# A change to a kernel

A Trainium2 kernel in Tile. Each change is traced through the code before it is run; then its result is given, and at the end why.

## The inputs

The reference program's inputs, by name, type and shape:

~~~text
x: float32 [4, 128, 96, 96]
L0_conv_in_proj_w: float32 [512, 32]
L0_conv_in_proj_b: float32 [512]
L0_conv_dw_w: float32 [256, 1, 5]
L0_conv_ssm_in_w: float32 [32, 256]
L0_conv_ssm_delta_w: float32 [32, 256]
L0_conv_ssm_delta_b: float32 [32]
L0_conv_ssm_b_w: float32 [32, 256]
L0_conv_ssm_b_b: float32 [32]
L0_conv_ssm_c_w: float32 [32, 256]
L0_conv_ssm_c_b: float32 [32]
L0_conv_ssm_d: float32 [32]
L0_conv_ssm_out_w: float32 [256, 32]
L0_conv_mix_w: float32 [256, 64]
L0_conv_mix_b: float32 [256]
L0_conv_out_proj_w: float32 [128, 256]
L0_conv_out_proj_b: float32 [128]
L0_conv_fuse_w: float32 [128, 512]
L0_conv_fuse_b: float32 [128]
~~~

## The kernel

This version passes the check below.

~~~python
from contextlib import ExitStack
import concourse.bass as bass
import concourse.tile as tile
from concourse import mybir
from concourse._compat import with_exitstack
from concourse.masks import make_identity
F32 = mybir.dt.float32
AF = mybir.ActivationFunctionType
ALU = mybir.AluOpType
P = 128
B, DIM, HH, WW = 4, 128, 96, 96
L = HH * WW
HID, MH, K = 256, 32, 5
GN_GROUPS, GN_EPS = 32, 1e-5
DMIN, DMAX = 0.999, 0.9999
PAD = K // 2
R = 4
LN = 16
NS = HH // LN
N = LN * WW // R
M = WW // R
LAG = 12
UB = 8
@with_exitstack
def conv_preact_kernel(
    ctx: ExitStack,
    tc: tile.TileContext,
    xr: bass.AP,
    xs: bass.AP,
    in_wT: bass.AP,
    in_b: bass.AP,
    dw_v: bass.AP,
    dw_c: bass.AP,
    proj_wT: bass.AP,
    proj_b: bass.AP,
    ssm_d: bass.AP,
    ssm_out_wT: bass.AP,
    mix_w: bass.AP,
    mix_b: bass.AP,
    out_w: bass.AP,
    out_b: bass.AP,
    fuse_wT: bass.AP,
    fuse_b: bass.AP,
    out: bass.AP,
):
    nc = tc.nc
    wp = ctx.enter_context(tc.tile_pool(name="weights", bufs=1))
    big = ctx.enter_context(tc.tile_pool(name="big", bufs=1))
    sp = ctx.enter_context(tc.tile_pool(name="stats", bufs=2))
    ps = ctx.enter_context(tc.tile_pool(name="psum", bufs=1, space=bass.MemoryType.PSUM))
    acc = big.tile([P, HH, R, M], F32, name="acc")
    accf = acc.rearrange("p h r m -> p (h r m)")
    x_in = [big.tile([P, R, N + 1], F32, name=f"x_in{s}") for s in range(2)]
    phases = [
        (b, order, dirs)
        for b in range(B)
        for order, dirs in (("V", ((0, 2), (1, 3))), ("H", ((2, 0), (3, 1))))
    ]
    units = []
    for ph, (b, order, dirs) in enumerate(phases):
        for st in range(NS):
            for p in range(R):
                for s in range(2):
                    units.append(
                        {
                            "b": b,
                            "order": order,
                            "lay": dirs[s][0],
                            "dir": dirs[s][1],
                            "st": st,
                            "step": ph * NS + st,
                            "p": p,
                            "s": s,
                            "k": 2 * p + s,
                            "id": f"{ph}_{st}_{p}_{s}",
                        }
                    )
    NU = len(units)
    def psx(name):
        return ps.tile([P, 512], F32, tag="x", bufs=5, name=name)
    gmean = wp.tile([P, P], F32, name="gmean")
    per = DIM // GN_GROUPS
    nc.gpsimd.memset(gmean, 1.0 / per)
    for base, step, mult in ((0, -per, 1), (per - 1, per, -1)):
        nc.gpsimd.affine_select(
            out=gmean,
            in_=gmean,
            compare_op=ALU.is_ge,
            fill=0.0,
            base=base,
            pattern=[[step, GN_GROUPS], [0, per]],
            channel_multiplier=mult,
        )
    gmask = wp.tile([P, 4], F32, name="gmask")
    nc.gpsimd.memset(gmask, 1.0)
    for base, step, mult in ((0, -MH, 1), (MH - 1, MH, -1)):
        nc.gpsimd.affine_select(
            out=gmask,
            in_=gmask,
            compare_op=ALU.is_ge,
            fill=0.0,
            base=base,
            pattern=[[step, 4]],
            channel_multiplier=mult,
        )
    eps = wp.tile([P, 1], F32, name="eps")
    nc.gpsimd.memset(eps, GN_EPS)
    SC = 384
    NSC = L // SC
    stats = {}
    def stats_of(b):
        if b not in stats:
            stats[b] = sp.tile([P, NSC, 6], F32, tag="bn", name=f"bn_{b}")
        return stats[b]
    def stats_finish(b):
        mv = sp.tile([P, 2], F32, tag="mv", name=f"mv_{b}")
        nc.vector.bn_aggr(mv, stats[b].rearrange("p c s -> p (c s)"))
        yield
        pm = psx(f"pm_{b}")
        nc.tensor.matmul(pm[:, 0:1], gmean, mv[:, 0:1], start=True, stop=True)
        norm = sp.tile([P, 2], F32, tag="norm", name=f"norm_{b}")
        nc.vector.tensor_copy(norm[:, 0:1], pm[:, 0:1])
        dev = sp.tile([P, 1], F32, tag="dev", name=f"dev_{b}")
        nc.vector.tensor_sub(dev, mv[:, 0:1], norm[:, 0:1])
        ex = sp.tile([P, 1], F32, tag="ex", name=f"ex_{b}")
        nc.vector.scalar_tensor_tensor(ex, dev, dev, mv[:, 1:2], ALU.mult, ALU.add)
        gm4 = sp.tile([P, 4], F32, tag="gm4", name=f"gm4_{b}")
        nc.vector.tensor_scalar_mul(gm4, gmask, norm[:, 0:1])
        yield
        pv = psx(f"pv_{b}")
        nc.tensor.matmul(pv[:, 0:1], gmean, ex, start=True, stop=True)
        std = sp.tile([P, 1], F32, tag="std", name=f"std_{b}")
        nc.scalar.activation(std, pv[:, 0:1], AF.Sqrt, bias=eps)
        nc.vector.reciprocal(norm[:, 1:2], std)
        wn = sp.tile([P, P], F32, tag="wn", name=f"wn_{b}")
        nc.vector.tensor_scalar_mul(wn, w_in, norm[:, 1:2])
        yield
        pb = psx(f"pbn_{b}")
        nc.tensor.matmul(pb[:, 0:4], wn, gm4, start=True, stop=True)
        bn = sp.tile([P, 4], F32, tag="bnorm", name=f"bnorm_{b}")
        nc.vector.tensor_sub(bn, b_in, pb[:, 0:4])
        nc.vector.tensor_scalar_mul(bn[:, 2:4], bn[:, 2:4], 0.5)
        bs = sp.tile([P, 2, 4], F32, tag="bsilu", name=f"bsilu_{b}")
        for q in range(R):
            for g in range(4):
                nc.gpsimd.tensor_copy(
                    bs[32 * q : 32 * q + 32, :, g], bn[32 * g : 32 * g + 32, 0:2]
                )
        stats[b] = (wn, bn, bs)
    b0 = phases[0][0]
    for c in range(NSC):
        part = accf[:, bass.ts(c, SC)]
        nc.sync.dma_start(part, xr[b0, :, bass.ts(c, SC)])
        nc.vector.bn_stats(stats_of(b0)[:, c, :], part)
    def load_front(step, s):
        if step * UB < NU:
            un = units[step * UB + s]
            nc.sync.dma_start(
                x_in[s][0:64, :, :],
                xs[un["b"], un["lay"], 0:64, :, bass.ds(un["st"] * N, N + 1)],
            )
    def gate_at(un):
        return (un["p"] + PAD) % R, (un["p"] + PAD) // R
    def load_gate(i):
        if i < NU:
            un = units[i]
            q, _ = gate_at(un)
            nc.sync.dma_start(
                x_in[un["s"]][64:P, q, :],
                xs[un["b"], un["lay"], 64:P, q, bass.ds(un["st"] * N, N + 1)],
            )
    for s in range(2):
        load_front(0, s)
    for i in range(UB):
        load_gate(i)
    def load(src, shape, name, pool=wp):
        t = pool.tile(shape, F32, tag=name, name=name)
        nc.scalar.dma_start(t, src)
        return t
    w_in = load(in_wT, [P, P], "w_in")
    b_in = load(in_b, [P, 4], "b_in")
    w_tap = load(dw_c, [P, K], "w_tap")
    w_proj = load(proj_wT, [P, 2, 4 * MH], "w_proj")
    b_proj = load(proj_b, [P, 2], "b_proj")
    d_sb = load(ssm_d, [P, 1], "d_sb")
    w_so = load(ssm_out_wT, [P, HID], "w_so")
    nc.vector.tensor_scalar_mul(b_proj[64:P, 0:1], b_proj[64:P, 0:1], 0.5)
    nc.vector.tensor_scalar_mul(
        w_proj[:, :, 2 * MH : 3 * MH], w_proj[:, :, 2 * MH : 3 * MH], 0.5
    )
    band = wp.tile([P, 2, R, 2, 4, 32], F32, name="band")
    w_fin = wp.tile([P, 4, 2, P], F32, name="w_fin")
    b_fin = wp.tile([P, 1], F32, name="b_fin")
    with tc.tile_pool(name="prep", bufs=1) as pp:
        w_dw = load(dw_v, [P, 2, 4, 8], "w_dw", pp)
        id32 = pp.tile([P, 32], F32, name="id32")
        ident = pp.tile([P, P], F32, name="ident")
        make_identity(nc, ident)
        for q in range(R):
            r = slice(32 * q, 32 * q + 32)
            nc.gpsimd.tensor_copy(id32[r, :], ident[r, r])
        for j in range(2):
            for p in range(R):
                for k in range(2):
                    for g in range(4):
                        m = R * k - p + R - 1
                        nc.gpsimd.tensor_scalar_mul(
                            band[:, j, p, k, g, :], id32, w_dw[:, j, g, m : m + 1]
                        )
        w_out = load(out_w, [P, HID], "w_out", pp)
        w_fuse = load(fuse_wT, [P, 4, P], "w_fuse", pp)
        b_mix = load(mix_b, [P, 2], "b_mix", pp)
        b_out = load(out_b, [P, 1], "b_out", pp)
        b_fuse = load(fuse_b, [P, 1], "b_fuse", pp)
        w_mix = pp.tile([P, 2, P], F32, name="w_mix")
        nc.gpsimd.memset(w_mix, 0.0)
        gm = HID // 4
        for g in range(4):
            r = (g % 2) * gm
            nc.scalar.dma_start(
                w_mix[r : r + gm, g // 2, r : r + gm], mix_w[g * gm : (g + 1) * gm, :]
            )
        w_of = pp.tile([P, 4, 2, P], F32, name="w_of")
        for d in range(4):
            for j in range(2):
                pt = psx(f"pof_{d}_{j}")
                nc.tensor.matmul(
                    pt[:, :P], w_out[:, bass.ts(j, P)], w_fuse[:, d, :], start=True, stop=True
                )
                nc.scalar.copy(w_of[:, d, j, :], pt[:, :P])
        for d in range(4):
            for j in range(2):
                pt = psx(f"pfin_{d}_{j}")
                nc.tensor.matmul(
                    pt[:, :P], w_mix[:, j, :], w_of[:, d, j, :], start=True, stop=True
                )
                nc.scalar.mul(w_fin[:, d, j, :], pt[:, :P], 0.5)
        pb = psx("pb")
        terms = [(w_of[:, d, j, :], b_mix[:, j : j + 1]) for d in range(4) for j in range(2)]
        terms += [(w_fuse[:, d, :], b_out) for d in range(4)]
        for i, (lhsT, rhs) in enumerate(terms):
            nc.tensor.matmul(
                pb[:, 0:1], lhsT, rhs, start=(i == 0), stop=(i == len(terms) - 1)
            )
        nc.vector.tensor_add(b_fin, pb[:, 0:1], b_fuse)
    wk = ctx.enter_context(tc.tile_pool(name="work", bufs=2))
    def stats_chunk(b, c):
        t = wk.tile([P, SC], F32, tag="xs", name=f"xs_{b}_{c}")
        nc.sync.dma_start(t, xr[b, :, bass.ts(c, SC)])
        nc.vector.bn_stats(stats_of(b)[:, c, :], t)
    def mm(o, col, lhsT, rhs, start, stop):
        r = slice(32 * col, 32 * col + 32)
        nc.tensor.matmul(o[r, : rhs.shape[-1]], lhsT, rhs, start=start, stop=stop,
                         skip_group_check=True)
    def by_taps(s, j):
        return s == 0 and j == 1
    sils = {}
    def rows(i, bi):
        front = gate = None
        if i is not None:
            step, k = divmod(i, UB)
            s, g = divmod(k, 4)
            un = units[step * UB + s]
            wn, bn, bsil = stats[un["b"]]
            if g == 0:
                sils[step, s] = wk.tile(
                    [P, 2, 4, N + 1], F32, tag=f"sil{s}", name=f"sil_{step}_{s}"
                )
            sil = sils[step, s]
            pf = [psx(f"pf_{i}_{j}") for j in range(2)]
            front = (un, wn, bsil, s, g, sil, pf)
        if bi is not None:
            bu = units[bi]
            gwn, gbn, _ = stats[bu["b"]]
            pg = [psx(f"pg_{bu['id']}_{j}") for j in range(2)]
            gate = (bu, gwn, gbn, pg)
        for c in range(4):
            if front:
                for j in range(2):
                    r = slice(32 * j, 32 * j + 32)
                    m, q = (c, g) if by_taps(s, j) else (g, c)
                    mm(pf[j], c, wn[r, 32 * m : 32 * m + 32], x_in[s][r, q, :], True, True)
            if gate:
                q, off = gate_at(bu)
                for j in range(2):
                    r = slice(64 + 32 * j, 96 + 32 * j)
                    mm(pg[j], c, gwn[r, 32 * c : 32 * c + 32],
                       x_in[bu["s"]][r, q, off : off + N], True, True)
        if gate:
            pz = ps.tile([P, 2, 512], F32, tag="z", name=f"pz_{bu['id']}")
            z = scans[bu["step"]][1]
            for c in range(4):
                for j in range(2):
                    r = slice(64 * j + 32 * bu["s"], 64 * j + 32 * bu["s"] + 32)
                    mm(pz[:, j, :], c, w_so[r, 128 * j + 32 * c : 128 * j + 32 * c + 32],
                       z[r, bu["p"], :], True, True)
        if gate:
            gv = wk.tile([P, 2, N], F32, tag="gv", name=f"gv_{bu['id']}")
            for j in range(2):
                nc.scalar.activation(
                    gv[:, j, :], pg[j][:, :N], AF.Tanh, bias=gbn[:, 2 + j : 3 + j], scale=0.5
                )
            load_gate(bi + UB)
            nc.vector.tensor_add(pz[:, :, :N], pz[:, :, :N], bu["u"])
            nc.vector.scalar_tensor_tensor(gv, gv, 1.0, pz[:, :, :N], ALU.add, ALU.mult)
            bu["v"] = gv
        if front:
            for j in range(2):
                nc.scalar.activation(
                    sil[:, j, g, :],
                    pf[j][:, : N + 1],
                    AF.Silu,
                    bias=bn[:, j : j + 1] if by_taps(s, j) else bsil[:, j, g : g + 1],
                )
            if g == 3:
                for j in range(2):
                    if un["st"] == 0:
                        r = (slice(0, P), slice(0, 2)) if by_taps(s, j) else (slice(0, 64), slice(0, 4))
                        nc.gpsimd.memset(sil[r[0], j, r[1], 0:1], 0.0)
                    if un["st"] == NS - 1:
                        r = (slice(0, P), slice(2, 4)) if by_taps(s, j) else (slice(64, P), slice(0, 4))
                        nc.gpsimd.memset(sil[r[0], j, r[1], N : N + 1], 0.0)
                load_front(step + 1, s)
    def conv(un, j):
        sil = sils[un["step"], un["s"]]
        pc = psx(f"pc_{un['id']}_{j}")
        for k in range(2):
            for g in range(4):
                mm(pc, g, band[:, j, un["p"], k, g, :], sil[:, j, g, k : k + N], k == 0, k == 1)
        nc.scalar.copy(un["u"][:, j, :], pc[:, :N])
    def new_u(un):
        un["u"] = wk.tile([P, 2, N], F32, tag="u", bufs=LAG + 1, name=f"u_{un['id']}")
    def taps(un, ks):
        sil, j = sils[un["step"], un["s"]], 1
        if 0 in ks:
            un["pt"] = psx(f"pt_{un['id']}")
        for k in ks:
            off, q = divmod(un["p"] + k, R)
            src, part = sil[:, j, q, off : off + N], un["pt"][:, :N]
            if k == 0:
                nc.scalar.activation(part, src, AF.Copy, scale=w_tap[:, 0:1])
            else:
                nc.vector.scalar_tensor_tensor(
                    un["u"][:, j, :] if k == K - 1 else part,
                    src,
                    w_tap[:, k : k + 1],
                    part,
                    ALU.mult,
                    ALU.add,
                )
    scans = {}
    qb, qc, qa, qs = (slice(MH * i, MH * (i + 1)) for i in range(4))
    def proj(i, which):
        un = units[i]
        step, p = un["step"], un["p"]
        if step not in scans:
            scans[step] = [
                wk.tile([P, N, R], F32, tag="t0", name=f"t0_{step}").rearrange("p n r -> p r n"),
                wk.tile([P, R, N], F32, tag="t1", name=f"t1_{step}"),
            ]
        ta, tb = scans[step]
        pp = ps.tile([P, 512], F32, tag="p", name=f"pp_{un['id']}_{which}")
        cols = (qb, qb, qa, qa) if which == 0 else (qc, qc, qs, qs)
        for j in range(2):
            for c in range(4):
                mm(pp, c, w_proj[:, j, cols[c]], units[i + c % 2]["u"][:, j, :], j == 0, j == 1)
        if which == 0:
            nc.scalar.activation(ta[:, p, :], pp[:, :N], AF.Tanh, bias=b_proj[:, 0:1])
            a = ta[64:P, p, :]
            half = (DMAX - DMIN) / 2
            nc.gpsimd.tensor_scalar(a, a, half, DMIN + half, ALU.mult, ALU.add)
            nc.gpsimd.tensor_scalar(a, a, 0.9999, 0.0001, ALU.min, ALU.max)
        else:
            nc.scalar.activation(
                tb[0:64, p, :], pp[0:64, :N], AF.Tanh, bias=b_proj[0:64, 1:2]
            )
            nc.scalar.activation(tb[64:P, p, :], pp[64:P, :N], AF.Copy, scale=d_sb[64:P, :])
            un["pp"] = pp
    def products(i):
        un = units[i]
        (ta, tb), p, pp = scans[un["step"]], un["p"], un["pp"]
        nc.vector.tensor_mul(ta[0:64, p, :], pp[64:P, :N], ta[0:64, p, :])
    def scan(step, part):
        ta = scans[step][0]
        seq = ta.rearrange("p r n -> p (n r)")
        r = bass.ts(part, R * N // 2)
        if part:
            init = ta[0:64, R - 1, N // 2 - 1 : N // 2]
        elif units[step * UB]["st"] == 0:
            init = 0.0
        else:
            init = scans[step - 1][0][0:64, R - 1, N - 1 : N]
        nc.vector.tensor_tensor_scan(
            seq[0:64, r], seq[64:P, r], seq[0:64, r], init, ALU.mult, ALU.add
        )
    def outputs(step, p):
        ta, tb = scans[step]
        nc.vector.tensor_mul(tb[0:64, p, :], tb[0:64, p, :], ta[0:64, p, :])
        nc.vector.tensor_add(tb[64:P, p, :], tb[0:64, p, :], tb[64:P, p, :])
        nc.gpsimd.tensor_copy(tb[0:64, p, :], tb[64:P, p, :])
    def accumulate(bu):
        b, s, p, st = bu["b"], bu["s"], bu["p"], bu["st"]
        py = psx(f"py_{bu['id']}")
        for j in range(2):
            for c in range(4):
                mm(py, c, w_fin[:, bu["dir"], j, 32 * c : 32 * c + 32], bu["v"][:, j, :],
                   j == 0, j == 1)
        y = py[:, :N]
        if s:
            y, p, st = y[:, ::-1], R - 1 - p, NS - 1 - st
        if bu["order"] == "V":
            part = acc.rearrange("p (m q) r c -> p m q r c", q=R)[
                :, :, p, :, bass.ds(st * LN // R, LN // R)
            ]
            y = y.rearrange("p (c r m) -> p m r c", r=R, m=M)
            nc.vector.tensor_add(part, y, part)
            return
        part = acc[:, bass.ts(st, LN), p, :]
        y = y.rearrange("p (h m) -> p h m", m=M)
        if s == 0:
            nc.vector.scalar_tensor_tensor(part, y, b_fin, part, ALU.add, ALU.add)
        else:
            nc.vector.tensor_add(part, y, part)
        if bu["st"] >= NS // 2 and bu["p"] == R - 1:
            r = bass.ts(st, LN * WW)
            nc.sync.dma_start(out[b, :, r], accf[:, r])
            if b + 1 < B:
                nc.sync.dma_start(accf[:, r], xr[b + 1, :, r])
    later = []
    def unit(t):
        bi, k = t - LAG, t % UB
        un = units[t] if t < NU else None
        if t % 2 and 0 <= t - 3 < NU:
            products(t - 3)
        if t % 2 and 0 <= t - 11 < NU:
            d = units[t - 11]
            outputs(d["step"], d["p"])
        if un and k % 2 == 0:
            taps(un, range(1, K))
        rows(t + UB if t + UB < NU else None, bi if 0 <= bi < NU else None)
        if un:
            conv(un, 0)
            if k % 2:
                conv(un, 1)
        if 0 <= bi - 1 < NU:
            accumulate(units[bi - 1])
        if later:
            next(later[0], None)
        if un and un["order"] == "V" and k % 2 == 0 and un["b"] + 1 < B:
            stats_chunk(un["b"] + 1, (un["st"] * UB + k) // 2)
            if un["st"] == NS - 1 and k == UB - 2:
                later[:] = [stats_finish(un["b"] + 1)]
        if k in (1, 2) and 0 <= t // UB - 1 < NU // UB:
            scan(t // UB - 1, k - 1)
        if k % 2 and un:
            proj(t - 1, 0)
        elif k % 2 == 0 and 2 <= t <= NU:
            proj(t - 2, 1)
        if t + 1 < NU:
            new_u(units[t + 1])
            if k % 2:
                taps(units[t + 1], [0])
    for _ in stats_finish(b0):
        pass
    for i in range(UB):
        rows(i, None)
    new_u(units[0])
    taps(units[0], [0])
    with tc.manual_schedule(
        engines={nc.tensor.engine, nc.vector.engine, nc.scalar.engine, nc.gpsimd.engine}
    ):
        for t in range(NU + LAG + 1):
            unit(t)
_NAMES = [
    "xr", "xs", "in_wT", "in_b", "dw_v", "dw_c", "proj_wT", "proj_b", "ssm_d", "ssm_out_wT",
    "mix_w", "mix_b", "out_w", "out_b", "fuse_wT", "fuse_b",
]
def kernel(**inputs):
    import numpy as np
    import concourse.bacc as bacc
    from concourse.bass_utils import run_bass_kernel_spmd
    v = {k.removeprefix("L0_conv_"): np.asarray(a) for k, a in inputs.items()}
    x = v["x"]
    def halves(wT):
        return wT.reshape(2, P, -1).transpose(1, 0, 2)
    seq_h = x.reshape(B, DIM, L)
    seq_v = x.transpose(0, 1, 3, 2).reshape(B, DIM, L)
    seqs = np.stack([seq_v, seq_v[:, :, ::-1], seq_h, seq_h[:, :, ::-1]], axis=1)
    seqs = np.pad(seqs, ((0, 0), (0, 0), (0, 0), (PAD, PAD)))
    dw = np.pad(v["dw_w"].reshape(2, 4, 32, K), ((0, 0), (0, 0), (0, 0), (R - 1, R)))
    bb, cb, db = v["ssm_b_b"], v["ssm_c_b"], v["ssm_delta_b"]
    laid = {
        "xr": x.reshape(B, DIM, HH, M, R).transpose(0, 1, 2, 4, 3).reshape(B, DIM, L),
        "xs": seqs.reshape(B, 4, DIM, L // R + 1, R).transpose(0, 1, 2, 4, 3),
        "in_wT": v["in_proj_w"].reshape(4, P, 32).transpose(0, 2, 1).reshape(P, P),
        "in_b": v["in_proj_b"].reshape(4, P).T,
        "dw_v": np.stack([dw[..., q : q + 8] for q in range(R)])
        .transpose(0, 3, 1, 2, 4)
        .reshape(P, 2, 4, 8),
        "dw_c": v["dw_w"].reshape(HID, K)[P:],
        "proj_wT": halves(
            np.concatenate(
                [v["ssm_b_w"], v["ssm_c_w"], v["ssm_delta_w"], v["ssm_in_w"]], axis=0
            ).T
        ),
        "proj_b": np.stack(
            [np.concatenate([bb, bb, db, db]), np.concatenate([cb, cb, cb, cb])], axis=1
        ),
        "ssm_d": np.tile(v["ssm_d"], 4).reshape(P, 1),
        "ssm_out_wT": np.tile(v["ssm_out_w"].T, (4, 1)),
        "mix_w": v["mix_w"],
        "mix_b": v["mix_b"].reshape(2, P).T,
        "out_w": v["out_proj_w"],
        "out_b": v["out_proj_b"].reshape(P, 1),
        "fuse_wT": v["fuse_w"].reshape(DIM, 4, DIM).transpose(2, 1, 0),
        "fuse_b": v["fuse_b"].reshape(P, 1),
    }
    nc = bacc.Bacc("TRN2", target_bir_lowering=False, num_devices=1)
    arrays, args = {}, []
    for name in _NAMES:
        a = np.ascontiguousarray(laid[name])
        arrays[f"in_{name}"] = a
        args.append(
            nc.dram_tensor(
                f"in_{name}", a.shape, mybir.dt.from_np(a.dtype), kind="ExternalInput"
            ).ap()
        )
    res = nc.dram_tensor("out_0", (B, DIM, L), F32, kind="ExternalOutput").ap()
    with tile.TileContext(nc) as tc:
        conv_preact_kernel(tc, *args, res)
    r = run_bass_kernel_spmd(nc, [arrays], core_ids=[0])
    y = r.results[0]["out_0"].reshape(B, DIM, HH, R, M)
    return np.ascontiguousarray(y.transpose(0, 1, 2, 4, 3)).reshape(B, DIM, HH, WW)
~~~

## The check

Each version is built for the chip and then run in the instruction-level simulator with its race detector on. The run must end, and the outputs must be finite and agree with the reference within bounds. A version can fail by a data race, a semaphore race, a deadlock, NaN or inf, wrong values, a read of memory that it has not written, or a refusal by the build. The simulator fills memory that was never written with NaN and refuses most reads of bytes that still belong to an earlier tile. Tile gives a tile its slot at its first write; tiles of one tag take their slots in the order in which the code first writes them, while other ready work may be reordered; a deadlock over slots is found when the kernel is built.

## Change 1, to the kernel above

~~~diff
--- before.py
+++ after.py
@@ -19,7 +19,7 @@
 NS = HH // LN
 N = LN * WW // R
 M = WW // R
-LAG = 12
+LAG = 6
 UB = 8
 @with_exitstack
 def conv_preact_kernel(
@@ -76,8 +76,11 @@
                         }
                     )
     NU = len(units)
-    def psx(name):
-        return ps.tile([P, 512], F32, tag="x", bufs=5, name=name)
+    psum = ps.tile([P, 8, 512], F32, name="psum")
+    GATE, FRONT, CONV_R, Y_F, SMALL = (0, 1), (2, 3), (0, 1), 2, 3
+    SSM, PROJ, Y_R, CONV_F = (4, 6), (5, 4), 6, 7
+    def bank(i):
+        return psum[:, i, :]
     gmean = wp.tile([P, P], F32, name="gmean")
     per = DIM // GN_GROUPS
     nc.gpsimd.memset(gmean, 1.0 / per)
@@ -116,7 +119,7 @@
         mv = sp.tile([P, 2], F32, tag="mv", name=f"mv_{b}")
         nc.vector.bn_aggr(mv, stats[b].rearrange("p c s -> p (c s)"))
         yield
-        pm = psx(f"pm_{b}")
+        pm = bank(SMALL)
         nc.tensor.matmul(pm[:, 0:1], gmean, mv[:, 0:1], start=True, stop=True)
         norm = sp.tile([P, 2], F32, tag="norm", name=f"norm_{b}")
         nc.vector.tensor_copy(norm[:, 0:1], pm[:, 0:1])
@@ -127,7 +130,7 @@
         gm4 = sp.tile([P, 4], F32, tag="gm4", name=f"gm4_{b}")
         nc.vector.tensor_scalar_mul(gm4, gmask, norm[:, 0:1])
         yield
-        pv = psx(f"pv_{b}")
+        pv = bank(SMALL)
         nc.tensor.matmul(pv[:, 0:1], gmean, ex, start=True, stop=True)
         std = sp.tile([P, 1], F32, tag="std", name=f"std_{b}")
         nc.scalar.activation(std, pv[:, 0:1], AF.Sqrt, bias=eps)
@@ -135,7 +138,7 @@
         wn = sp.tile([P, P], F32, tag="wn", name=f"wn_{b}")
         nc.vector.tensor_scalar_mul(wn, w_in, norm[:, 1:2])
         yield
-        pb = psx(f"pbn_{b}")
+        pb = bank(SMALL)
         nc.tensor.matmul(pb[:, 0:4], wn, gm4, start=True, stop=True)
         bn = sp.tile([P, 4], F32, tag="bnorm", name=f"bnorm_{b}")
         nc.vector.tensor_sub(bn, b_in, pb[:, 0:4])
@@ -223,19 +226,19 @@
         w_of = pp.tile([P, 4, 2, P], F32, name="w_of")
         for d in range(4):
             for j in range(2):
-                pt = psx(f"pof_{d}_{j}")
+                pt = bank(2 * (d % 4) + j)
                 nc.tensor.matmul(
                     pt[:, :P], w_out[:, bass.ts(j, P)], w_fuse[:, d, :], start=True, stop=True
                 )
                 nc.scalar.copy(w_of[:, d, j, :], pt[:, :P])
         for d in range(4):
             for j in range(2):
-                pt = psx(f"pfin_{d}_{j}")
+                pt = bank(2 * (d % 4) + j)
                 nc.tensor.matmul(
                     pt[:, :P], w_mix[:, j, :], w_of[:, d, j, :], start=True, stop=True
                 )
                 nc.scalar.mul(w_fin[:, d, j, :], pt[:, :P], 0.5)
-        pb = psx("pb")
+        pb = bank(0)
         terms = [(w_of[:, d, j, :], b_mix[:, j : j + 1]) for d in range(4) for j in range(2)]
         terms += [(w_fuse[:, d, :], b_out) for d in range(4)]
         for i, (lhsT, rhs) in enumerate(terms):
@@ -255,8 +258,7 @@
     def by_taps(s, j):
         return s == 0 and j == 1
     sils = {}
-    def rows(i, bi):
-        front = gate = None
+    def rows(i, bi, front_banks=FRONT):
         if i is not None:
             step, k = divmod(i, UB)
             s, g = divmod(k, 4)
@@ -267,86 +269,83 @@
                     [P, 2, 4, N + 1], F32, tag=f"sil{s}", name=f"sil_{step}_{s}"
                 )
             sil = sils[step, s]
-            pf = [psx(f"pf_{i}_{j}") for j in range(2)]
-            front = (un, wn, bsil, s, g, sil, pf)
         if bi is not None:
             bu = units[bi]
             gwn, gbn, _ = stats[bu["b"]]
-            pg = [psx(f"pg_{bu['id']}_{j}") for j in range(2)]
-            gate = (bu, gwn, gbn, pg)
+            gq, off = gate_at(bu)
         for c in range(4):
-            if front:
-                for j in range(2):
+            for j in range(2):
+                if i is not None:
                     r = slice(32 * j, 32 * j + 32)
                     m, q = (c, g) if by_taps(s, j) else (g, c)
-                    mm(pf[j], c, wn[r, 32 * m : 32 * m + 32], x_in[s][r, q, :], True, True)
-            if gate:
-                q, off = gate_at(bu)
-                for j in range(2):
+                    mm(bank(front_banks[j]), c, wn[r, 32 * m : 32 * m + 32], x_in[s][r, q, :],
+                       True, True)
+                if bi is not None:
                     r = slice(64 + 32 * j, 96 + 32 * j)
-                    mm(pg[j], c, gwn[r, 32 * c : 32 * c + 32],
-                       x_in[bu["s"]][r, q, off : off + N], True, True)
-        if gate:
-            pz = ps.tile([P, 2, 512], F32, tag="z", name=f"pz_{bu['id']}")
-            z = scans[bu["step"]][1]
-            for c in range(4):
-                for j in range(2):
-                    r = slice(64 * j + 32 * bu["s"], 64 * j + 32 * bu["s"] + 32)
-                    mm(pz[:, j, :], c, w_so[r, 128 * j + 32 * c : 128 * j + 32 * c + 32],
-                       z[r, bu["p"], :], True, True)
-        if gate:
+                    mm(bank(GATE[j]), c, gwn[r, 32 * c : 32 * c + 32],
+                       x_in[bu["s"]][r, gq, off : off + N], True, True)
+        if bi is not None:
             gv = wk.tile([P, 2, N], F32, tag="gv", name=f"gv_{bu['id']}")
             for j in range(2):
                 nc.scalar.activation(
-                    gv[:, j, :], pg[j][:, :N], AF.Tanh, bias=gbn[:, 2 + j : 3 + j], scale=0.5
+                    gv[:, j, :],
+                    bank(GATE[j])[:, :N],
+                    AF.Tanh,
+                    bias=gbn[:, 2 + j : 3 + j],
+                    scale=0.5,
                 )
             load_gate(bi + UB)
-            nc.vector.tensor_add(pz[:, :, :N], pz[:, :, :N], bu["u"])
-            nc.vector.scalar_tensor_tensor(gv, gv, 1.0, pz[:, :, :N], ALU.add, ALU.mult)
             bu["v"] = gv
-        if front:
+        if i is not None:
             for j in range(2):
                 nc.scalar.activation(
                     sil[:, j, g, :],
-                    pf[j][:, : N + 1],
+                    bank(front_banks[j])[:, : N + 1],
                     AF.Silu,
                     bias=bn[:, j : j + 1] if by_taps(s, j) else bsil[:, j, g : g + 1],
                 )
             if g == 3:
                 for j in range(2):
+                    tap = by_taps(s, j)
                     if un["st"] == 0:
-                        r = (slice(0, P), slice(0, 2)) if by_taps(s, j) else (slice(0, 64), slice(0, 4))
-                        nc.gpsimd.memset(sil[r[0], j, r[1], 0:1], 0.0)
+                        r, q = (slice(0, P), slice(0, 2)) if tap else (slice(0, 64), slice(0, 4))
+                        nc.gpsimd.memset(sil[r, j, q, 0:1], 0.0)
                     if un["st"] == NS - 1:
-                        r = (slice(0, P), slice(2, 4)) if by_taps(s, j) else (slice(64, P), slice(0, 4))
-                        nc.gpsimd.memset(sil[r[0], j, r[1], N : N + 1], 0.0)
+                        r, q = (slice(0, P), slice(2, 4)) if tap else (slice(64, P), slice(0, 4))
+                        nc.gpsimd.memset(sil[r, j, q, N : N + 1], 0.0)
                 load_front(step + 1, s)
+    def ssm_out(bi):
+        pair = units[bi], units[bi + 1]
+        z, p = scans[pair[0]["step"]][1], pair[0]["p"]
+        for c in range(4):
+            for s in range(2):
+                for j in range(2):
+                    r = slice(64 * j + 32 * s, 64 * j + 32 * s + 32)
+                    mm(bank(SSM[s] + j), c, w_so[r, 128 * j + 32 * c : 128 * j + 32 * c + 32],
+                       z[r, p, :], True, True)
+        for s, bu in enumerate(pair):
+            pz, gv = psum[:, SSM[s] : SSM[s] + 2, :N], bu["v"]
+            nc.vector.tensor_add(pz, pz, bu["u"])
+            nc.vector.scalar_tensor_tensor(gv, gv, 1.0, pz, ALU.add, ALU.mult)
     def conv(un, j):
         sil = sils[un["step"], un["s"]]
-        pc = psx(f"pc_{un['id']}_{j}")
+        pc = bank(CONV_R[j] if un["s"] else CONV_F)
         for k in range(2):
             for g in range(4):
                 mm(pc, g, band[:, j, un["p"], k, g, :], sil[:, j, g, k : k + N], k == 0, k == 1)
         nc.scalar.copy(un["u"][:, j, :], pc[:, :N])
     def new_u(un):
-        un["u"] = wk.tile([P, 2, N], F32, tag="u", bufs=LAG + 1, name=f"u_{un['id']}")
+        un["u"] = wk.tile([P, 2, N], F32, tag="u", bufs=2 * LAG + 2, name=f"u_{un['id']}")
     def taps(un, ks):
         sil, j = sils[un["step"], un["s"]], 1
-        if 0 in ks:
-            un["pt"] = psx(f"pt_{un['id']}")
         for k in ks:
             off, q = divmod(un["p"] + k, R)
-            src, part = sil[:, j, q, off : off + N], un["pt"][:, :N]
+            src, part = sil[:, j, q, off : off + N], un["u"][:, j, :]
             if k == 0:
                 nc.scalar.activation(part, src, AF.Copy, scale=w_tap[:, 0:1])
             else:
                 nc.vector.scalar_tensor_tensor(
-                    un["u"][:, j, :] if k == K - 1 else part,
-                    src,
-                    w_tap[:, k : k + 1],
-                    part,
-                    ALU.mult,
-                    ALU.add,
+                    part, src, w_tap[:, k : k + 1], part, ALU.mult, ALU.add
                 )
     scans = {}
     qb, qc, qa, qs = (slice(MH * i, MH * (i + 1)) for i in range(4))
@@ -356,30 +355,28 @@
         if step not in scans:
             scans[step] = [
                 wk.tile([P, N, R], F32, tag="t0", name=f"t0_{step}").rearrange("p n r -> p r n"),
-                wk.tile([P, R, N], F32, tag="t1", name=f"t1_{step}"),
+                wk.tile([P, R, N], F32, tag="t1", bufs=3, name=f"t1_{step}"),
             ]
         ta, tb = scans[step]
-        pp = ps.tile([P, 512], F32, tag="p", name=f"pp_{un['id']}_{which}")
+        pp = bank(PROJ[which])
         cols = (qb, qb, qa, qa) if which == 0 else (qc, qc, qs, qs)
         for j in range(2):
             for c in range(4):
                 mm(pp, c, w_proj[:, j, cols[c]], units[i + c % 2]["u"][:, j, :], j == 0, j == 1)
-        if which == 0:
-            nc.scalar.activation(ta[:, p, :], pp[:, :N], AF.Tanh, bias=b_proj[:, 0:1])
-            a = ta[64:P, p, :]
-            half = (DMAX - DMIN) / 2
-            nc.gpsimd.tensor_scalar(a, a, half, DMIN + half, ALU.mult, ALU.add)
-            nc.gpsimd.tensor_scalar(a, a, 0.9999, 0.0001, ALU.min, ALU.max)
-        else:
+        if which == 1:
             nc.scalar.activation(
                 tb[0:64, p, :], pp[0:64, :N], AF.Tanh, bias=b_proj[0:64, 1:2]
             )
             nc.scalar.activation(tb[64:P, p, :], pp[64:P, :N], AF.Copy, scale=d_sb[64:P, :])
-            un["pp"] = pp
-    def products(i):
+    def inputs(i):
         un = units[i]
-        (ta, tb), p, pp = scans[un["step"]], un["p"], un["pp"]
-        nc.vector.tensor_mul(ta[0:64, p, :], pp[64:P, :N], ta[0:64, p, :])
+        ta, p = scans[un["step"]][0], un["p"]
+        nc.scalar.activation(ta[:, p, :], bank(PROJ[0])[:, :N], AF.Tanh, bias=b_proj[:, 0:1])
+        a = ta[64:P, p, :]
+        half = (DMAX - DMIN) / 2
+        nc.gpsimd.tensor_scalar(a, a, half, DMIN + half, ALU.mult, ALU.add)
+        nc.gpsimd.tensor_scalar(a, a, 0.9999, 0.0001, ALU.min, ALU.max)
+        nc.vector.tensor_mul(ta[0:64, p, :], bank(PROJ[1])[64:P, :N], ta[0:64, p, :])
     def scan(step, part):
         ta = scans[step][0]
         seq = ta.rearrange("p r n -> p (n r)")
@@ -395,12 +392,12 @@
         )
     def outputs(step, p):
         ta, tb = scans[step]
-        nc.vector.tensor_mul(tb[0:64, p, :], tb[0:64, p, :], ta[0:64, p, :])
-        nc.vector.tensor_add(tb[64:P, p, :], tb[0:64, p, :], tb[64:P, p, :])
+        nc.gpsimd.tensor_mul(ta[64:P, p, :], tb[0:64, p, :], ta[0:64, p, :])
+        nc.gpsimd.tensor_add(tb[64:P, p, :], ta[64:P, p, :], tb[64:P, p, :])
         nc.gpsimd.tensor_copy(tb[0:64, p, :], tb[64:P, p, :])
     def accumulate(bu):
         b, s, p, st = bu["b"], bu["s"], bu["p"], bu["st"]
-        py = psx(f"py_{bu['id']}")
+        py = bank(Y_R if s else Y_F)
         for j in range(2):
             for c in range(4):
                 mm(py, c, w_fin[:, bu["dir"], j, 32 * c : 32 * c + 32], bu["v"][:, j, :],
@@ -427,50 +424,58 @@
             if b + 1 < B:
                 nc.sync.dma_start(accf[:, r], xr[b + 1, :, r])
     later = []
-    def unit(t):
-        bi, k = t - LAG, t % UB
-        un = units[t] if t < NU else None
-        if t % 2 and 0 <= t - 3 < NU:
-            products(t - 3)
-        if t % 2 and 0 <= t - 11 < NU:
-            d = units[t - 11]
+    def pair(t):
+        i, k, bi = 2 * t, t % R, 2 * (t - LAG)
+        conv_here = i < NU
+        front = i + UB if i + UB < NU else None
+        back = 0 <= bi < NU
+        if 0 <= i - 2 < NU:
+            inputs(i - 2)
+        rows(front, bi if back else None)
+        if 0 <= bi - 2 < NU:
+            accumulate(units[bi - 1])
+        if conv_here:
+            conv(units[i], 0)
+        if k < 2 and 0 <= t // R - 1 < NU // UB:
+            scan(t // R - 1, k)
+        if 0 <= i - 10 < NU:
+            d = units[i - 10]
             outputs(d["step"], d["p"])
-        if un and k % 2 == 0:
-            taps(un, range(1, K))
-        rows(t + UB if t + UB < NU else None, bi if 0 <= bi < NU else None)
-        if un:
-            conv(un, 0)
-            if k % 2:
-                conv(un, 1)
-        if 0 <= bi - 1 < NU:
-            accumulate(units[bi - 1])
+        if conv_here:
+            un = units[i]
+            if un["order"] == "V" and un["b"] + 1 < B:
+                stats_chunk(un["b"] + 1, un["st"] * R + k)
+                if un["st"] == NS - 1 and k == R - 1:
+                    later[:] = [stats_finish(un["b"] + 1)]
+        if front is not None or back:
+            rows(None if front is None else front + 1, bi + 1 if back else None)
+        if back:
+            ssm_out(bi)
+        if conv_here:
+            new_u(units[i + 1])
+            for j in range(2):
+                conv(units[i + 1], j)
+        if back:
+            accumulate(units[bi])
         if later:
             next(later[0], None)
-        if un and un["order"] == "V" and k % 2 == 0 and un["b"] + 1 < B:
-            stats_chunk(un["b"] + 1, (un["st"] * UB + k) // 2)
-            if un["st"] == NS - 1 and k == UB - 2:
-                later[:] = [stats_finish(un["b"] + 1)]
-        if k in (1, 2) and 0 <= t // UB - 1 < NU // UB:
-            scan(t // UB - 1, k - 1)
-        if k % 2 and un:
-            proj(t - 1, 0)
-        elif k % 2 == 0 and 2 <= t <= NU:
-            proj(t - 2, 1)
-        if t + 1 < NU:
-            new_u(units[t + 1])
-            if k % 2:
-                taps(units[t + 1], [0])
+        if i + 2 < NU:
+            new_u(units[i + 2])
+            taps(units[i + 2], range(K))
+        if conv_here:
+            proj(i, 1)
+            proj(i, 0)
     for _ in stats_finish(b0):
         pass
     for i in range(UB):
-        rows(i, None)
+        rows(i, None, (2 * (i % 2), 2 * (i % 2) + 1))
     new_u(units[0])
-    taps(units[0], [0])
+    taps(units[0], range(K))
     with tc.manual_schedule(
         engines={nc.tensor.engine, nc.vector.engine, nc.scalar.engine, nc.gpsimd.engine}
     ):
-        for t in range(NU + LAG + 1):
-            unit(t)
+        for t in range(NU // 2 + LAG + 1):
+            pair(t)
 _NAMES = [
     "xr", "xs", "in_wT", "in_b", "dw_v", "dw_c", "proj_wT", "proj_b", "ssm_d", "ssm_out_wT",
     "mix_w", "mix_b", "out_w", "out_b", "fuse_wT", "fuse_b",
~~~

### Trace

1. Hunks, in order.
- `LAG` 12 → 6, now counted in pairs.
- `psx` (tag x, 5 bufs) and tags z, p give way to one tile `psum` [P,8,512] with fixed banks: GATE 0,1; FRONT 2,3; CONV_R 0,1; Y_F 2; SMALL 3; SSM 4-5 and 6-7; PROJ 5,4; Y_R 6; CONV_F 7.
- `stats_finish` uses bank 3; prep uses banks 0..7, `pb` bank 0.
- `rows` interleaves front and gate matmuls; the SSM part moves to `ssm_out`.
- `conv` uses bank 7 or 0/1; `u` bufs 13 → 14; `taps` accumulates in `u[:,1,:]`.
- `t1` bufs 2 → 3; the tanh, clamp and product move into `inputs`.
- `outputs` moves to GpSimd, with `ta[64:P]` as scratch.
- `accumulate` uses bank 6 or 2.
- `unit(t)` becomes `pair(t)`; the prologue alternates front banks (0,1), (2,3).

2. PSUM size. 8 × 512 × 4 B = 16 KiB per partition, exactly the 8 banks, and no other PSUM tile remains. Each matmul writes at most N+1 = 385 columns of one bank.

3. SBUF, bytes per partition. big: 36864 + 2×6160 = 49184. Weights: band 2×4×2×4×32×4 = 8192, w_fin 4096, w_proj 1024, w_so 1024, w_in 512, gmean 512, small ones, about 15.6 K. Stats: about 2.7 K. Work: xs 3072, sil 2×2×12320 = 49280, gv 6144, u 14×3072 = 43008, t0 12288, t1 18432; sum 132224. Total about 199,700 B against about 212,992 usable. It fits with some 13 KB spare.

4. Bank lifetimes inside `pair(t)`, in code order. Is any bank overwritten before its reader?
- 4, 5: `proj(i,1)` writes 4, `proj(i,0)` writes 5 at the end of pair t. `inputs(i-2)` opens pair t+1 and reads both; `ssm_out` writes 4, 5 only afterwards and reads them before the next `proj`.
- 0, 1: each gate write is read by its Tanh in the same `rows`; `conv(units[i+1], j)` follows and copies out at once.
- 2, 3: front writes are read by Silu within `rows`; `accumulate(units[bi])` (bank 2) and the `stats_finish` stage (bank 3) each write and read with no yield between.
- 6, 7: `accumulate(units[bi-1])` in 6 and `conv(units[i],0)` in 7 are drained before `ssm_out` writes them.
Every value is consumed in program order, and Tile serialises same-bank accesses of two engines inside one tensor.

5. Row tiles sharing a bank. The Trainium skill, "PSUM — Partial Sum Buffer", warns that writes from different row tiles into one bank need software ordering; two TensorE instructions get only queue order from Tile. In `rows`, row tiles 0, 32, 64, 96 go to banks 2, 3, 0, 1. In `ssm_out`, (s,j) = (0,0) row 0 bank 4, (0,1) row 64 bank 5, (1,0) row 32 bank 6, (1,1) row 96 bank 7. All distinct. Between successive users of a bank stands a ScalarE or VectorE read that the later matmul waits on, for example bank 0: gate matmul, Tanh, conv matmul. In the prologue, `rows(1)` uses 2, 3 with rows 0, 32, and `rows(2)` reuses 0, 1 behind the Silu reads. The reader chain closes it.

6. Accumulation bits. `conv`, `proj` and `accumulate` start once per quadrant (`k == 0` or `j == 0`), and the zero region is bank × quadrant, so the four groups do not clear each other. The VectorE write `tensor_add(pz, pz, u)` into 4, 5 is overwritten by the starting matmuls of `proj`.

7. Scan pipeline, step S. `proj` runs at pairs 4S..4S+3, `inputs` at 4S+1..4S+4. `scan(S,0)` at 4S+4 comes after `inputs` for p=3 in the same pair; `scan(S,1)` runs at 4S+5. `outputs` takes unit 2t−10, so p=0 at 4S+5, placed after the scan, and p=3 at 4S+8. `ssm_out(bi)` handles pair t−6: p=0 at 4S+6, p=3 at 4S+9, each one pair after its `outputs`. The scratch write to `ta[64:P,p,:]` destroys the decays only after both scan halves have read them, and the carry `scans[step-1][0][0:64,...]` is untouched.

8. Slots.
- t0 (2): S+2 is first written in `inputs` at 4S+9; S is last used at 4S+8 (carry and `outputs`).
- t1 (3): S+3 is written at 4S+12, S last read at 4S+9.
- u (14): unit 2t+2 is written at the end of pair t and needs unit 2t−12 = bi, read by `ssm_out` earlier in that pair. Unit 2t+1 needs 2t−13, done in pair t−1. First-write order is even, odd, ascending.
- gv (2): `rows` writes gv(bi) while gv(bi−1) is live and gv(bi−2) was accumulated in pair t−1. gv(bi+1) is written after `accumulate(units[bi-1])`.
- sil (2 per tag): sil(S+1,0) starts at 4S, and sil(S−1,0) is last read by `conv` at 4S−1. sil(S+1,0) is complete at 4S+1, before `taps(units[8S+8])` at 4S+3; sil(S+1,1) completes at 4S+3.
No wait points forward in code order.

9. Stats timing, batch 0 → 1. The chunk index st×4+k covers 0..23. At t=23 `later` is set and `next` runs `bn_aggr` in the same pair; stages follow at 24, 25, 26. The first front of batch 1 is unit 96 at t=44. Until t=26 `stats[1]` is the chunk tile and no `rows` reads it. The two-buffer `wn` of batch 0 is last read at t=53, and batch 2's is written at t=72.

10. Gate loads and `acc`. `load_gate(bi+UB)` still follows the gate matmuls of unit bi, in ascending order. Accumulation order is bi−1, bi, ascending, as before; at st=3 the s=0 store of chunk 3 follows the s=1 additions made at st=2. Last trips: t=197 gives bi=382; t=198 gives bi−2=382 and accumulates unit 383.

11. New operands. `taps` reads two SBUF inputs and a scalar, all from partition 0, in place. GpSimd touches no PSUM. `tensor_mul(ta[64:P], tb[0:64], ta[0:64])` has both inputs at 0, `tensor_add` both at 64, so input start partitions match. The output is shifted by 64 partitions, as in the unchanged `tensor_copy(tb[0:64], tb[64:P])`; the Trainium skill does not say whether a two-input GpSimd instruction accepts this shift.

12. GpSimd neighbours. The Trainium skill, "GPSIMD Engine Reference", warns that consecutive Pool instructions are no barrier between cores. The mul → add → copy chain is read-after-write on tracked tile bytes, so Tile places the waits. The strided `ta[64:P,p,:]` write comes after the scan's read by a tracked dependency. The arithmetic, C·h + d·x, is unchanged.

13. Weighing. No certain fault was found in space, slots, bank lifetimes or indices. The riskiest new access is `inputs` reading banks 4 and 5 across a pair boundary, closed by `inputs(i - 2)` standing first in `pair`, ahead of `ssm_out(bi)`. Residual risks are a refusal of the shifted GpSimd multiply and a bank conflict between row tiles flagged by the detector. The version is expected to pass.

Verdict before the run: it passes the check (chance of passing: 77 in 100).

### Result

The version passed the check. It also gave the right result on a Trainium2 chip.

## Why change 1 passed

A near version deadlocked:

~~~text
DeadlockException: Deadlock detected!
Tile xs_1_11_1691 (needed by I-1692, InstDMACopy from kernel.py::252) is waiting for a slot of tag 'xs' of pool 'work' (bufs=2); all of that tag's slots are held by xs_1_10_1547, xs_1_9_1401.
Tile t1_2_1334 (needed by I-1343, InstActivation from kernel.py::367) is waiting for a slot of tag 't1' of pool 'work' (bufs=2); all of that tag's slots are held by t1_0_498, t1_1_821.
If the tiles on a line above must be live at the same time, raise bufs= for their tag or give some of them another tag.
  line 534, in kernel: with tile.TileContext(nc) as tc:
~~~

From that version to this one:

~~~diff
--- before.py
+++ after.py
@@ -356,5 +356,5 @@
             scans[step] = [
                 wk.tile([P, N, R], F32, tag="t0", name=f"t0_{step}").rearrange("p n r -> p r n"),
-                wk.tile([P, R, N], F32, tag="t1", name=f"t1_{step}"),
+                wk.tile([P, R, N], F32, tag="t1", bufs=3, name=f"t1_{step}"),
             ]
         ta, tb = scans[step]
~~~

The place that decides between the two versions is the `t1` tag. Tile gives a slot at the first write (the stated rule), and for step S that write is the Tanh in `proj(i, 1)` at pair 4S. The last read of `t1` for step S is `ssm_out(bi)` at pair 4S+9. With `bufs=3`, step S+3 is first written at 4S+12, after the release.

With two slots, `t1_2` is written at pair 8 while `t1_0` is held until pair 9, which is the message's `t1` line. The code closes the cycle. The stalled activation must read `bank(PROJ[1])`, bank 4. The pair-9 `ssm_out` matmuls that release `t1_0` overwrite bank 4 (`SSM[0]`), so they wait on that read. The `xs` line is likely a consequence: chunks 9 and 10 are held until `bn_stats` runs, and it is queued on VectorE in pairs 9 and 10, behind the stall.

The original kernel also has two `t1` slots, and its write comes early too: `proj(t - 2, 1)` at t = 8S+18 against the last read at 8S+19. There `pz` has its own tag `z`, and TensorE likely reaches those matmuls without the waiting activation. Fixed banks and the two `rows` calls ahead of `ssm_out` remove that slack, so the third slot is needed.

The trace in hindsight. Step 8 decided it: `t1` of S+3 is written at 4S+12 and S is last read at 4S+9. Step 13 named banks 4 and 5 as the riskiest place instead.

Step 9 has one false number: "batch 2's is written at t=72". `bn_aggr` runs at 71, `pm` at 72 and `wn` at 73, which is still after t=53.

Step 12 rested on an assumption that Tile places waits between consecutive GpSimd instructions. The build accepted the shifted GpSimd multiply left open in step 11, the race detector flagged no bank conflict, and the chip run gave the right result.

To carry over. When a pipeline's lag or stage order changes, count for each pool tag the trip of the new tile's first write against the trip of the last read of the tile it replaces. If the write comes first, check whether the releasing instruction waits on the stalled writer through a shared PSUM bank or an in-order engine queue.
